# A change to a kernel

A Trainium2 kernel in raw Bass. Each change is traced through the code before it is run; then its result is given, and at the end why.

## The inputs

From the reference program:

~~~python
kernel_name = 'mk_flamingo_gated_d1_seqx_r4_53f67a'
~~~

The reference program's inputs, by name, type and shape:

~~~text
x: float32 [4, 512, 512]
itok_BxS_13_99985: int32 [4, 512]
ctx_2048: float32 [4, 512, 512]
g_xattn: float32 [1]
g_ffn: float32 [1]
L0_ffn_Wr: float32 [512, 8]
L0_ffn_br: float32 [8]
L0_ffn_Wd: float32 [8, 512, 16]
L0_ffn_bd: float32 [8, 16]
L0_ffn_Wu: float32 [8, 16, 512]
L0_ffn_bu: float32 [8, 512]
~~~

## The kernel

This version passes the check below. Parts that the changes do not touch are left out, as marked.

~~~python
import numpy as np
import concourse.bass as bass
from concourse import mybir
from contextlib import ExitStack
def kernel_body(
    nc: bass.Bass,
    x: bass.AP,
    tok: bass.AP,
    ctx_w: bass.AP,
    g_xattn: bass.AP,
    g_ffn: bass.AP,
    Wr: bass.AP,
    br: bass.AP,
    Wd: bass.AP,
    bd: bass.AP,
    Wu: bass.AP,
    bu: bass.AP,
    out: bass.AP,
):
    fp32, fp16 = mybir.dt.float32, mybir.dt.float16
    i32, u32 = mybir.dt.int32, mybir.dt.uint32
    ALU = mybir.AluOpType
    ACT = mybir.ActivationFunctionType
    AX = mybir.AxisListType
    P = 128
    B, S, D = x.shape
    N = B * S
    E = ctx_w.shape[0]
    KC = D // P
    C = N // P
    T = N // P
    NP = T + E - 1
    LATE = E - 1
    VOCAB = 25000
    PER_EXPERT = VOCAB // E
    EF, _, R = Wd.shape
    ER = EF * R
    HC = ER + EF
    BONUS = 3.0 * (1.0 - min(1 / 1250, 1.0))
    EPS = 1e-5
    WK = 10
    PK = 15
    SB = 127 + 63 + WK
    ONE_EXP = float(1 << 23)
# ... lines 45 to 47 left out
    with ctx:
        def sb(name, shape, dt=fp32):
            return ctx.enter_context(nc.sbuf_tensor(name, shape, dt))
        def pb(name, shape, dt=fp32):
            return ctx.enter_context(nc.psum_tensor(name, shape, dt))
        def sem(name):
            return ctx.enter_context(nc.semaphore(name))
        ident = sb("ident", [P, P])
        before = sb("before", [P, P])
# ... lines 57 to 59 left out
        pair_no = sb("pair_no", [P, NP])
# ... lines 61 to 69 left out
        end_slot = sb("end_slot", [P, E])
# ... lines 71 to 79 left out
        hot_slot = sb("hot_slot", [P, C, P], fp16)
        is_tile = sb("is_tile", [P, C, T])
        hot_tile = sb("hot_tile", [P, C, T], fp16)
        hot_pair = sb("hot_pair", [P, C, NP], fp16)
        rows_of = sb("rows_of", [P, T], u32)
        in_pair = sb("in_pair", [P, NP])
        start_i = sb("start_i", [P, E - 1], i32)
        start_f = sb("start_f", [P, E - 1])
        first_pair = sb("first_pair", [P, E - 1])
# ... lines 89 to 92 left out
        pair_tile_i = sb("pair_tile_i", [P, NP], i32)
# ... lines 94 to 130 left out
        Q = 32
# ... lines 132 to 145 left out
        xs = sb("xs", [P, 2 * T, D])
        x1 = xs[:, T:2 * T, :]
        st1 = sb("st1", [P, 6])
        mv1 = sb("mv1", [P, 2])
# ... lines 150 to 182 left out
        ps_hT = pb("ps_hT", [P, KC, P])
        ps_a = pb("ps_a", [P, D])
        ps_pT = pb("ps_pT", [P, KC, P])
        ps_y = pb("ps_y", [P, D])
        ps_h2T = pb("ps_h2T", [P, KC, P])
        ps_hid = pb("ps_hid", [P, D])
        ps_wT = pb("ps_wT", [P, KC, P])
        ps_o = pb("ps_o", [P, D])
# ... lines 191 to 197 left out
        s_route = sem("s_route")
        s_counts = sem("s_counts")
        s_rows_mm = sem("s_rows_mm")
# ... lines 201 to 203 left out
        s_expert = sem("s_expert")
# ... lines 205 to 208 left out
        s_topall = sem("s_topall")
# ... lines 210 to 214 left out
        s_wlo = sem("s_wlo")
# ... lines 216 to 221 left out
        x_in = sem("x_in")
        stats1 = sem("stats1")
        aggr1 = sem("aggr1")
        rstd1 = sem("rstd1")
# ... lines 226 to 262 left out
        def some(n, off, i):
            return 0 <= i + off < n
        def pipeline(eng, step, first, pairs, tiles):
            def work(i):
                return ([(some(NP, off, i), i + off == 0) for off in pairs]
                        + [(some(T, off, i), i + off == 0) for off in tiles])
            end = max(NP - min(pairs), T - min(tiles))
            while first < end:
                last = first + 1
                while last < end and work(last) == work(first):
                    last += 1
                if last == first + 1:
                    step(first, first)
                else:
                    with eng.Fori(first, last) as i:
                        step(i, first)
                first = last
        def col(k):
            return bass.ds(k, 1)
        def flat(row):
            return row.rearrange("p o d -> p (o d)")
        def wait_last(eng, done, k):
            if not (isinstance(k, int) and k == 0):
                eng.wait_ge(done, k)
        AHEAD = 4
        w_banks = [[ps_pT, ps_y, ps_wT, ps_o], [ps_h2T, ps_wT, ps_o, ps_y],
                   [ps_y, ps_h2T, ps_wT, ps_o], [ps_h2T, ps_wT, ps_o, ps_hid]]
        def w_bank(e, kc):
            bank = w_banks[e][kc]
            return bank[:, :, :].rearrange("p c q -> p (c q)") if len(bank.shape) == 3 else bank[:, :]
        def last_in_bank(e, kc):
            before_it = [n + 1 for n in range(e * KC + kc)
                         if w_banks[n // KC][n % KC] is w_banks[e][kc]]
            return before_it[-1] if before_it else 0
        ACT_SQ = [KC] * (E - 1) + [0]
        GROUPS = [(0, 1), (1, 2), (2, 4)]
        group_of = [n for n, (e0, e1) in enumerate(GROUPS) for _ in range(e0, e1)]
        act_sq_until = [sum(ACT_SQ[:e + 1]) for e in range(E)]
        @block.sync
        def _(sp):
            sp.dma_start(tok_i[:, :], tok.rearrange("b (q c) -> (b q) c", c=C)).then_inc(s_tok, 16)
            for e in range(E):
                sp.dma_start(w_nat[:, e, :, :], ctx_w[e, :, :].rearrange("(c p) k -> p c k", p=P))\
                  .then_inc(s_wload[e], 16)
            sp.dma_start(gates_in[:, 0:1], g_xattn.rearrange("(a n) -> a n", a=1).to_broadcast([P, 1])).then_inc(s_small, 16)
            sp.dma_start(gates_in[:, 1:2], g_ffn.rearrange("(a n) -> a n", a=1).to_broadcast([P, 1])).then_inc(s_small, 16)
            sp.dma_start(b_in[:, 0:ER], bd.rearrange("(a e) r -> a (e r)", a=1).to_broadcast([P, ER])).then_inc(s_small, 16)
            sp.dma_start(b_in[:, ER:HC], br.rearrange("(a e) -> a e", a=1).to_broadcast([P, EF])).then_inc(s_small, 16)
            sp.dma_start(wr_nat[:, :, :], Wr.rearrange("(p c) e -> p c e", c=KC)).then_inc(s_small, 16)
            sp.dma_start(wd_nat[:, :, :, :], Wd.rearrange("e (p c) r -> p e (c r)", c=KC)).then_inc(s_small, 16)
            sp.dma_start(wu_nat[:, :], Wu.rearrange("e r d -> (e r) d")).then_inc(s_small, 16)
            sp.wait_ge(s_const, 2)
            for n in range(3):
                sp.dma_start(bu_nat[n * Q:n * Q + EF, :], bu[:, :]).then_inc(s_small, 16)
            for t in range(T):
                sp.wait_ge(s_gather[t], 16)
                sp.sem_inc(x_in, 1)
            sp.wait_ge(s_scatter, 16 * T)
        @block.gpsimd
        def _(pool):
            g = nc.gpsimd
            g.memset(neg_half[:, :], -0.5).then_inc(s_pool, 1)
            g.memset(before[:, :], 1.0).then_inc(s_pool, 1)
            g.memset(ident[:, :], 0.0).then_inc(s_pool, 1)
            g.memset(ones[:, :], 1.0)
            pool.wait_ge(s_pool, 3)
            g.affine_select(out=ident[:, :], in_=ident[:, :], compare_op=ALU.not_equal, fill=1.0,
                            base=0, pattern=[[-1, P]], channel_multiplier=1)
            g.affine_select(out=before[:, :], in_=before[:, :], compare_op=ALU.is_gt, fill=0.0,
                            base=0, pattern=[[1, P]], channel_multiplier=-1)
            g.iota(row_id1[:, :], pattern=[[1, C]], base=1, channel_multiplier=C,
                   allow_small_or_imprecise_dtypes=True)
            g.iota(pair_no[:, :], pattern=[[1, NP]], base=0, channel_multiplier=0,
                   allow_small_or_imprecise_dtypes=True)
            g.iota(slot_no[:, :], pattern=[[1, P]], base=0, channel_multiplier=0,
                   allow_small_or_imprecise_dtypes=True).then_inc(s_const, 1)
            g.memset(bu_nat[:, :], 0.0)
            g.memset(w_rep[:, :, :], 0.0)
            g.memset(sq_parts[:, :], 0.0).then_inc(s_const, 1)
            pool.wait_ge(s_gather_rows, 1)
            def gather(t):
                if t < T:
                    g.indirect_dma_start(
                        out=xs[:, t, :], out_offset=None, in_=x_rows[:, :],
                        in_offset=bass.IndirectOffsetOnAxis(ap=rows_of[:, t:t + 1], axis=0),
                    ).then_inc(s_gather[t], 16)
            for t in range(AHEAD):
                gather(t)
            steps = [0]
            def then(ins):
                steps[0] += 1
                ins.then_inc(rs_step, 1)
                pool.wait_ge(rs_step, steps[0])
            def rstd(n, mv, k, done):
                then(g.tensor_scalar(ve[:, n, k:k + 1], mv[:, 1:2], EPS, None, ALU.add))
                then(g.tensor_tensor(rs[:, n, k:k + 1], ve[:, n, k:k + 1], neg_half[:, :], ALU.pow))
                g.tensor_scalar(mrs[:, n, k:k + 1], mv[:, 0:1], -1.0, rs[:, n, k:k + 1],
                                ALU.mult, ALU.mult).then_inc(done, 1)
            for i in range(-3, T + LATE + 3):
                if some(T, 3, i):
                    pool.wait_ge(aggr1, i + 4)
                    rstd(0, mv1, i + 3, rstd1)
                gather(i + 3 + AHEAD)
                k = i - 1 - LATE
                if 0 <= k < T:
                    pool.wait_ge(aggr2, k + 1)
                    rstd(1, mv2, k, rstd2)
                k = i - 3 - LATE
                if 0 <= k < T:
                    pool.wait_ge(out_done, k + 1)
                    g.indirect_dma_start(
                        out=out_rows[:, :],
                        out_offset=bass.IndirectOffsetOnAxis(ap=rows_of[:, k:k + 1], axis=0),
                        in_=x1[:, k, :], in_offset=None,
                    ).then_inc(s_scatter, 16)
        @block.tensor
        def _(pe):
            mm, tr = nc.tensor.matmul, nc.tensor.transpose
            def w_blocks(e):
                pe.wait_ge(s_wload[e], 16)
                for kc in range(KC):
                    if last_in_bank(e, kc):
                        pe.wait_ge(s_wlo, last_in_bank(e, kc))
                    for c in range(KC):
                        last = tr(w_bank(e, kc)[:, c * P:(c + 1) * P],
                                  w_nat[:, e, c, kc * P:(kc + 1) * P], ident[:, :])
                    last.then_inc(s_wT, 1)
            def top_norms(n):
                e0, e1 = GROUPS[n]
                pe.wait_ge(s_partsq, n + 1)
                if n:
                    pe.wait_ge(s_scale, n)
                for e in range(e0, e1):
                    last = tr(ps_hid[0:1, (e - e0) * P:(e - e0 + 1) * P], part_sq[:, e:e + 1], ident[:, :])
                last.then_inc(s_sqT, 1)
                pe.wait_ge(s_topsq, n + 1)
                mm(ps_hid[:, 2 * P:2 * P + e1 - e0], ones[0:1, :], top_sq[:, e0:e1],
                   start=True, stop=True).then_inc(s_topall, 1)
            pe.wait_ge(s_const, 1)
            pe.wait_ge(s_counts, 1)
            mm(ps_hid[:, 0:E], before[:, :], per_row[:, :], start=True, stop=True)
            mm(ps_hid[:, E:2 * E], ones[:, :], per_row[:, :], start=True, stop=True).then_inc(s_rows_mm, 1)
            w_blocks(0)
            pe.wait_ge(s_hot, 1)
            for c in range(C):
                last = mm(ps_hT[:, 0, 0:T], hot_slot[:, c, :], hot_tile[:, c, :],
                          start=(c == 0), stop=(c == C - 1))
            last.then_inc(s_rows_mm, 1)
            top_norms(0)
            pe.wait_ge(s_hot_pair, 1)
            for c in range(C):
                last = mm(ps_hT[:, 1, 0:NP], hot_slot[:, c, :], hot_pair[:, c, :],
                          start=(c == 0), stop=(c == C - 1))
            last.then_inc(s_rows_mm, 1)
            w_blocks(1)
            top_norms(1)
            def split_product(ps, lhs_hi, lhs_lo, e):
                for kc in range(KC):
                    hi = w_hi[:, bass.ds(e, 1), kc, :].rearrange("p e n -> p (e n)")
                    lo = w_lo[:, bass.ds(e, 1), kc, :].rearrange("p e n -> p (e n)")
                    mm(ps[:, :], lhs_hi[:, kc, :], hi, start=(kc == 0), stop=False)
                    mm(ps[:, :], lhs_hi[:, kc, :], lo, start=False, stop=False)
                    last = mm(ps[:, :], lhs_lo[:, kc, :], hi, start=False, stop=(kc == KC - 1))
                return last
            def expert_of(k):
                return pe.value_load(expert_i[0:1, col(k)], min_val=0, max_val=E - 1)
            def step(i, i0):
                e_last = expert_of(i - 1) if some(NP, -1, i0) else None
                e_now = expert_of(i) if some(NP, 0, i0) else None
                if some(T, -3 - LATE, i0):
                    k = i - 3 - LATE
                    pe.wait_ge(h2T_lo_done, k + 1)
                    wait_last(pe, hid_done, k)
                    for c in range(KC):
                        mm(ps_hid[:, 0:HC], h2T_hi[:, c, :], w_in_hi[:, c, :], start=(c == 0), stop=False)
                        mm(ps_hid[:, 0:HC], h2T_hi[:, c, :], w_in_lo[:, c, :], start=False, stop=False)
                        last = mm(ps_hid[:, 0:HC], h2T_lo[:, c, :], w_in_hi[:, c, :],
                                  start=False, stop=(c == KC - 1))
                    last.then_inc(hid_mm, 1)
                if some(T, -4 - LATE, i0):
                    k = i - 4 - LATE
                    pe.wait_ge(wtT_lo_done, k + 1)
                    wait_last(pe, out_done, k)
                    mm(ps_o[:, :], wtT_hi[:, :], wu_hi[:, :], start=True, stop=False)
                    mm(ps_o[:, :], wtT_hi[:, :], wu_lo[:, :], start=False, stop=False)
                    mm(ps_o[:, :], wtT_lo[:, :], wu_hi[:, :], start=False, stop=False)
                    mm(ps_o[:, :], gwT[:, :], bu3[:, :], start=False, stop=True).then_inc(o_mm, 1)
                if some(NP, -1, i0):
                    k = i - 1
                    pe.wait_ge(prod_done, k + 1)
                    for c in range(KC):
                        last = tr(ps_pT[:, c, :], prod[:, c * P:(c + 1) * P], ident[:, :])
                    last.then_inc(pT_done, 1)
                if some(NP, 0, i0):
                    k = i
                    if isinstance(i, int) and i < E:
                        pe.wait_ge(s_wlo, (i + 1) * KC)
                    pe.wait_ge(hT_lo_done, k + 1)
                    split_product(ps_a, hT_hi, hT_lo, e_now).then_inc(a_done, 1)
                if some(NP, 1, i0):
                    k = i + 1
                    pe.wait_ge(normed1, k + 1)
                    for c in range(KC):
                        last = tr(ps_hT[:, c, :], h[:, c * P:(c + 1) * P], ident[:, :])
                    last.then_inc(hT_done, 1)
                if some(T, -2 - LATE, i0):
                    k = i - 2 - LATE
                    pe.wait_ge(normed2, k + 1)
                    for c in range(KC):
                        last = tr(ps_h2T[:, c, :], h2[:, c, :], ident[:, :])
                    last.then_inc(h2T_done, 1)
                if some(T, -3 - LATE, i0):
                    k = i - 3 - LATE
                    pe.wait_ge(weighted_done, k + 1)
                    wait_last(pe, wtT_lo_done, k)
                    tr(ps_wT[:, 0, :], weighted[:, :], ident[:, :])
                    tr(ps_wT[0:Q3, 1, :], w_rep[:, :, :].rearrange("p a q -> p (a q)"),
                       ident[:, :]).then_inc(wtT_done, 1)
                if some(NP, -1, i0):
                    k = i - 1
                    pe.wait_ge(pT_lo_done, k + 1)
                    wait_last(pe, x1_done, k)
                    if isinstance(k, int) and k == 0:
                        pe.wait_ge(s_wlo, 2 * KC + 1)
                    split_product(ps_y, pT_hi, pT_lo, e_last).then_inc(y_done, 1)
            pe.wait_ge(s_expert, 1)
            step(-1, -1)
            step(0, 0)
            top_norms(2)
            w_blocks(2)
            step(1, 1)
            pe.wait_ge(s_scale, len(GROUPS))
            w_blocks(3)
            step(2, 2)
            pe.wait_ge(s_ffn_part, 1)
            pe.wait_ge(s_wlo, E * KC)
            mm(ps_hid[:, 0:2], ones[:, :], ffn_parts[:, :], start=True, stop=True).then_inc(s_ffn_tot, 1)
            step(3, 3)
            step(4, 4)
            step(5, 5)
            pe.wait_ge(s_ffn_w, 1)
            pipeline(pe, step, 6, (-1, 0, 1), (-2 - LATE, -3 - LATE, -4 - LATE))
        @block.scalar
        def _(act):
            a = nc.scalar.activation
            def square_sums(e):
                act.wait_ge(s_wload[e], 16)
                for c in range(ACT_SQ[e]):
                    n = 1 + (act_sq_until[e - 1] if e else 0) + c
                    act.wait_ge(s_sq, n)
                    a(sq_act[:, :], w_nat[:, e, c, :], ACT.Square,
                      accum_out=row_sq[:, e, c:c + 1]).then_inc(s_sq, 1)
            def high_parts(e):
                act.wait_ge(s_scale, group_of[e] + 1)
                for kc in range(KC):
                    act.wait_ge(s_wT, e * KC + kc + 1)
                    a(w_hi[:, e, kc, :], w_bank(e, kc), ACT.Copy, scale=s_w[:, e:e + 1]).then_inc(s_whi, 1)
            def ffn_squares():
                act.wait_ge(s_small, 16 * 10)
# ... lines 522 to 532 left out
            def ffn_high_parts():
                act.wait_ge(s_ffn_scale, 2)
                a(w_in_hi[:, :, 0:ER].rearrange("p c (e r) -> p e c r", r=R), wd_nat[:, :, :, :],
                  ACT.Copy, scale=s_ffn[:, 0:1])
                a(w_in_hi[:, :, ER:HC], wr_nat[:, :, :], ACT.Copy, scale=s_ffn[:, 0:1])
                a(wu_hi[:, :], wu_nat[:, :], ACT.Copy, scale=s_ffn[:, 1:2])
                a(bu3[:, :], bu_nat[:, :], ACT.Copy, scale=s_ffn[0:Q3, 1:2]).then_inc(s_ffn_hi, 1)
            def step(i, i0):
                if some(NP, -1, i0):
                    k = i - 1
                    act.wait_ge(pT_done, k + 1)
                    wait_last(act, y_done, k)
                    a(pT_hi[:, :, :], ps_pT[:, :, :], ACT.Copy).then_inc(pT_hi_done, 1)
                if some(T, -3 - LATE, i0):
                    k = i - 3 - LATE
                    act.wait_ge(gap_done, k + 1)
                    a(half_tanh[:, :], gap[:, :], ACT.Tanh, scale=half_inv[:, :]).then_inc(tanh_done, 1)
                if some(T, -2 - LATE, i0):
                    k = i - 2 - LATE
                    act.wait_ge(rstd2, k + 1)
                    wait_last(act, h2T_done, k)
                    a(h2[:, :, :], x1[:, col(k), :].rearrange("p o (q c) -> p c (o q)", c=KC),
                      ACT.Identity, bias=mrs[:, 1, col(k)], scale=rs[:, 1, col(k)]).then_inc(normed2, 1)
                if some(NP, 0, i0):
                    k = i
                    act.wait_ge(a_done, k + 1)
                    a(silu[:, :], ps_a[:, :], ACT.Silu, scale=inv_t[:, col(k)]).then_inc(silu_done, 1)
                if some(NP, 1, i0):
                    k = i + 1
                    act.wait_ge(hT_done, k + 1)
                    wait_last(act, a_done, k)
                    a(hT_hi[:, :, :], ps_hT[:, :, :], ACT.Copy).then_inc(hT_hi_done, 1)
                if some(T, -2 - LATE, i0):
                    k = i - 2 - LATE
                    act.wait_ge(h2T_done, k + 1)
                    wait_last(act, hid_mm, k)
                    a(h2T_hi[:, :, :], ps_h2T[:, :, :], ACT.Copy).then_inc(h2T_hi_done, 1)
                if some(T, -3 - LATE, i0):
                    k = i - 3 - LATE
                    act.wait_ge(wtT_done, k + 1)
                    wait_last(act, o_mm, k)
                    a(wtT_hi[:, :], ps_wT[:, 0, :], ACT.Copy)
                    a(gwT[:, :], ps_wT[0:Q3, 1, :], ACT.Copy).then_inc(wtT_hi_done, 1)
                if some(NP, 2, i0):
                    k = i + 2
                    tile = act.value_load(pair_tile_i[0:1, col(k)], min_val=0, max_val=T - 1)
                    act.wait_ge(rstd1, k + 1 if some(T, 2, i0) else T)
                    wait_last(act, hT_done, k)
                    a(h[:, :], flat(xs[:, col(tile), :]), ACT.Identity,
                      bias=mrs[:, 0, col(tile)], scale=rs[:, 0, col(tile)]).then_inc(normed1, 1)
            act.wait_ge(s_pool, 1)
            a(sq_act[0:1, 0:1], neg_half[0:1, :], ACT.Silu).then_inc(s_sq, 1)
            act.wait_ge(s_sq, 1)
            square_sums(0)
            square_sums(1)
            high_parts(0)
            high_parts(1)
            act.wait_ge(s_expert, 1)
            step(-2, -2)
            act.wait_ge(s_small, 16 * 10)
            a(gates[:, :], gates_in[:, :], ACT.Tanh).then_inc(s_gates, 1)
            step(-1, -1)
            square_sums(2)
            act.wait_ge(s_tables, 1)
            step(0, 0)
            high_parts(2)
            step(1, 1)
            high_parts(3)
            act.wait_ge(s_tables, 2)
            step(2, 2)
            ffn_squares()
            step(3, 3)
            ffn_high_parts()
            pipeline(act, step, 4, (-1, 0, 1, 2), (2, -2 - LATE, -3 - LATE))
        @block.vector
        def _(dve):
            v = nc.vector
            steps = [0]
            def then(ins):
                steps[0] += 1
                ins.then_inc(s_route, 1)
                dve.wait_ge(s_route, steps[0])
# ... lines 615 to 619 left out
            for e in range(1, E):
                last = v.tensor_scalar(ge[:, e, :], tok_i[:, :], float(e * PER_EXPERT), None, ALU.is_ge)
            then(last)
            then(v.tensor_tensor(member[:, :, :], ge[:, 0:E, :], ge[:, 1:E + 1, :], ALU.subtract))
            v.reduce_sum(per_row[:, :], member[:, :, :], axis=AX.X).then_inc(s_counts, 1)
            then(v.tensor_tensor_scan(run[:, :], member[:, :, :].rearrange("p e c -> p (e c)"),
                                      zeros[:, :], 0.0, ALU.add, ALU.add))
            then(v.tensor_copy(prev_end[:, 1:E],
                               run[:, :].rearrange("p (e c) -> p e c", c=C)[:, 0:E - 1, C - 1]))
            then(v.reduce_sum(token_e[:, :], ge[:, 1:E, :].rearrange("p e c -> p c e"), axis=AX.X))
            dve.wait_ge(s_const, 1)
            v.tensor_copy(slot_no16[:, :], slot_no[:, :])
            dve.wait_ge(s_rows_mm, 1)
            totals = ps_hid[:, E:2 * E]
            then(v.scalar_tensor_tensor(shift[:, :], ps_hid[:, 0:E], -1.0, prev_end[:, :],
                                        ALU.add, ALU.subtract))
            then(v.tensor_tensor(shift[:, :], shift[:, :], totals, ALU.subtract))
            then(v.tensor_tensor_scan(end_slot[:, :], totals, zeros[:, 0:E], 0.0, ALU.add, ALU.add))
            then(v.tensor_tensor(shift[:, :], shift[:, :], end_slot[:, :], ALU.add))
            then(v.tensor_tensor(cand[:, :, :], run[:, :].rearrange("p (e c) -> p e c", c=C),
                                 shift[:, :].unsqueeze(2).to_broadcast([P, E, C]), ALU.add))
            then(v.tensor_tensor(cand[:, :, :], cand[:, :, :], member[:, :, :], ALU.mult))
            then(v.reduce_sum(slot1[:, :], cand[:, :, :].rearrange("p e c -> p c e"), axis=AX.X))
            then(v.tensor_copy(slot_i[:, :], slot1[:, :]))
            v.tensor_scalar(tile_i[:, :], slot_i[:, :], 7, None, ALU.logical_shift_right)
            then(v.tensor_scalar(in_tile_i[:, :], slot_i[:, :], P - 1, None, ALU.bitwise_and))
            v.tensor_copy(tile_f[:, :], tile_i[:, :])
            then(v.tensor_copy(in_tile_f[:, :], in_tile_i[:, :]))
            v.tensor_tensor(hot_slot[:, :, :], in_tile_f[:, :].unsqueeze(2).to_broadcast([P, C, P]),
                            slot_no16[:, :].unsqueeze(1).to_broadcast([P, C, P]), ALU.is_equal)
            then(v.tensor_tensor(is_tile[:, :, :], tile_f[:, :].unsqueeze(2).to_broadcast([P, C, T]),
                                 pair_no[:, 0:T].unsqueeze(1).to_broadcast([P, C, T]), ALU.is_equal))
            v.tensor_tensor(hot_tile[:, :, :], is_tile[:, :, :],
                            row_id1[:, :].unsqueeze(2).to_broadcast([P, C, T]),
                            ALU.mult).then_inc(s_hot, 1)
            then(v.tensor_tensor(pair_f[:, :], tile_f[:, :], token_e[:, :], ALU.add))
            def square_sums(e):
                dve.wait_ge(s_wload[e], 16)
                for c in range(ACT_SQ[e], KC):
                    then(v.tensor_tensor_reduce(
                        out=sq_dve[:, :], in0=w_nat[:, e, c, :], in1=w_nat[:, e, c, :], scale=1.0,
                        scalar=0.0, op0=ALU.mult, op1=ALU.add, accum_out=row_sq[:, e, c:c + 1]))
            def top_rows(n):
                e0, e1 = GROUPS[n]
                dve.wait_ge(s_sq, 1 + act_sq_until[e1 - 1])
                v.reduce_max(part_sq[:, e0:e1], row_sq[:, e0:e1, :], axis=AX.X).then_inc(s_partsq, 1)
            def scales(n):
                e0, e1 = GROUPS[n]
                dve.wait_ge(s_sqT, n + 1)
                for e in range(e0, e1):
                    last = v.reduce_max(top_sq[:, e:e + 1], ps_hid[0:1, (e - e0) * P:(e - e0 + 1) * P],
                                        axis=AX.X)
                last.then_inc(s_topsq, 1)
                dve.wait_ge(s_topall, n + 1)
                then(v.tensor_copy(top_all[:, e0:e1], ps_hid[:, 2 * P:2 * P + e1 - e0]))
                then(v.tensor_scalar(half_exp[:, e0:e1], top_all[:, e0:e1].bitcast(i32), 24, None,
                                     ALU.logical_shift_right))
                v.tensor_scalar(scale_w[:, e0:e1], half_exp[:, e0:e1], -ONE_EXP, SB * ONE_EXP,
                                ALU.mult, ALU.add).then_inc(s_scale, 1)
            def low_parts(e, blocks=range(KC)):
                for kc in blocks:
                    dve.wait_ge(s_whi, e * KC + kc + 1)
                    v.scalar_tensor_tensor(w_lo[:, e, kc, :], w_bank(e, kc), s_w[:, e:e + 1],
                                           w_hi[:, e, kc, :],
                                           ALU.mult, ALU.subtract).then_inc(s_wlo, 1)
            def row_numbers():
                dve.wait_ge(s_rows_mm, 2)
                v.tensor_scalar(rows_of[:, :], ps_hT[:, 0, 0:T], -1.0, None, ALU.add)\
                 .then_inc(s_gather_rows, 1)
            def hot_pairs():
                v.tensor_tensor(hot_pair[:, :, :], pair_f[:, :].unsqueeze(2).to_broadcast([P, C, NP]),
                                pair_no[:, :].unsqueeze(1).to_broadcast([P, C, NP]),
                                ALU.is_equal).then_inc(s_hot_pair, 1)
            def pairs():
                then(v.tensor_copy(start_i[:, :], end_slot[:, 0:E - 1]))
                then(v.tensor_scalar(start_i[:, :], start_i[:, :], 7, None, ALU.logical_shift_right))
                then(v.tensor_copy(start_f[:, :], start_i[:, :]))
                then(v.tensor_tensor(first_pair[:, :], start_f[:, :], pair_no[:, 1:E], ALU.add))
                for e in range(E - 1):
                    last = v.tensor_scalar(past[:, e, :], pair_no[:, :], first_pair[:, e:e + 1], None, ALU.is_ge)
                then(last)
                then(v.reduce_sum(expert_f[:, :], past[:, :, :].rearrange("p e t -> p t e"), axis=AX.X))
                then(v.tensor_tensor(pair_tile[:, :], pair_no[:, :], expert_f[:, :], ALU.subtract))
                then(v.tensor_scalar(pair_tile[:, :], pair_tile[:, :], float(T - 1), None, ALU.min))
                v.tensor_copy(pair_tile_i[:, :], pair_tile[:, :])
                v.memset(again[:, 0:1], 0.0)
                then(v.tensor_tensor(again[:, 1:NP], pair_tile[:, 1:NP], pair_tile[:, 0:NP - 1], ALU.is_equal))
                then(v.scalar_tensor_tensor(source_f[:, :], again[:, :], float(T), pair_tile[:, :],
                                            ALU.mult, ALU.add))
                v.tensor_copy(source_i[:, :], source_f[:, :])
                dve.wait_ge(s_rows_mm, 3)
                then(v.tensor_copy(in_pair[:, :], ps_hT[:, 1, 0:NP]))
                v.tensor_copy(expert_i[:, :], expert_f[:, :]).then_inc(s_expert, 1)
                dve.wait_ge(s_expert, 1)
            def tables(p0, p1):
                cols, seen = slice(p0, p1), min(p1, E)
                then(v.tensor_copy(half_exp_f[:, 0:seen], half_exp[:, 0:seen]))
                for e in range(seen):
                    last = v.tensor_scalar(exp_of[:, e, cols], expert_f[:, cols], float(e),
                                           half_exp_f[:, e:e + 1], ALU.is_equal, ALU.mult)
                then(last)
                then(v.reduce_sum(exp_t[:, cols], exp_of[:, 0:seen, cols].rearrange("p e t -> p t e"),
                                  axis=AX.X))
                v.tensor_scalar(prod_bits[:, cols], exp_t[:, cols], -ONE_EXP, (SB - PK) * ONE_EXP,
                                ALU.mult, ALU.add)
                then(v.tensor_scalar(inv_bits[:, cols], exp_t[:, cols], ONE_EXP, (254 - SB) * ONE_EXP,
                                     ALU.mult, ALU.add))
                then(v.tensor_tensor(inv2[:, cols], inv_t[:, cols], inv_t[:, cols], ALU.mult))
                then(v.tensor_tensor(inv3[:, cols], inv2[:, cols], inv_t[:, cols], ALU.mult))
                if p0 == 0:
                    dve.wait_ge(s_gates, 1)
                    v.tensor_scalar(b_in[:, ER:HC], b_in[:, ER:HC], BONUS, None, ALU.add)\
                     .then_inc(s_ffn_scale, 1)
                then(v.tensor_scalar(y_all[:, cols], inv3[:, cols], gates[:, 0:1], 2.0 ** PK, ALU.mult,
                                     ALU.mult))
                v.tensor_tensor(y_t[:, cols], y_all[:, cols], in_pair[:, cols],
                                ALU.mult).then_inc(s_tables, 1)
            def ffn_scales():
                dve.wait_ge(s_ffn_sq, 5)
                then(v.reduce_sum(ffn_parts[:, 0:1], sq_parts[:, 0:3], axis=AX.X))
                then(v.tensor_scalar(ffn_parts[0:1, 0:1], ffn_parts[0:1, 0:1], 1.0, None, ALU.add))
                v.reduce_sum(ffn_parts[:, 1:2], sq_parts[:, 3:5], axis=AX.X).then_inc(s_ffn_part, 1)
                dve.wait_ge(s_ffn_tot, 1)
                then(v.tensor_copy(ffn_tot[:, :], ps_hid[:, 0:2]))
                then(v.tensor_scalar(ffn_half[:, :], ffn_tot[:, :].bitcast(i32), 24, None,
                                     ALU.logical_shift_right))
                then(v.tensor_scalar(ffn_inv_bits[:, :], ffn_half[:, :], ONE_EXP, (254 - SB) * ONE_EXP,
                                     ALU.mult, ALU.add))
                then(v.tensor_scalar(ffn_bits[:, :], ffn_half[:, :], -ONE_EXP, SB * ONE_EXP,
                                     ALU.mult, ALU.add))
                then(v.tensor_tensor(inv_both[:, :], s_ffn_inv[:, 0:1], s_ffn_inv[:, 1:2], ALU.mult))
                then(v.tensor_tensor(out_coef[:, :], inv_both[:, :], gates[:, 1:2], ALU.mult))
                v.tensor_scalar(half_inv[:, :], s_ffn_inv[:, 0:1], 0.5, None, ALU.mult)\
                 .then_inc(s_ffn_scale, 1)
            def ffn_low_parts():
                v.tensor_scalar(b_s[:, :], b_in[:, :], s_ffn[:, 0:1], None, ALU.mult)
                dve.wait_ge(s_ffn_hi, 1)
                for c in range(KC):
                    v.scalar_tensor_tensor(w_in_lo[:, c, 0:ER].rearrange("p (e r) -> p e r", r=R),
                                           wd_nat[:, :, c, :], s_ffn[:, 0:1],
                                           w_in_hi[:, c, 0:ER].rearrange("p (e r) -> p e r", r=R),
                                           ALU.mult, ALU.subtract)
                v.scalar_tensor_tensor(w_in_lo[:, :, ER:HC], wr_nat[:, :, :], s_ffn[:, 0:1],
                                       w_in_hi[:, :, ER:HC], ALU.mult, ALU.subtract)
                v.scalar_tensor_tensor(wu_lo[:, :], wu_nat[:, :], s_ffn[:, 1:2], wu_hi[:, :],
                                       ALU.mult, ALU.subtract)
                low = slice(2 * Q, 2 * Q + EF)
                v.scalar_tensor_tensor(bu3[low, :], bu_nat[low, :], s_ffn[low, 1:2], bu3[low, :],
                                       ALU.mult, ALU.subtract).then_inc(s_ffn_w, 1)
            def gate(n):
                v.memset(gate_cell[:, n:n + 1], 0.0)
            def step(i, i0):
                if some(NP, -1, i0):
                    k = i - 1
                    dve.wait_ge(pT_hi_done, k + 1)
                    v.tensor_tensor(pT_lo[:, :, :], ps_pT[:, :, :], pT_hi[:, :, :],
                                    ALU.subtract).then_inc(pT_lo_done, 1)
                if some(T, -3 - LATE, i0):
# ... lines 778 to 781 left out
                    v.scalar_tensor_tensor(w8[:, :], half_dif[:, :], half_tanh[:, :], half_sum[:, :],
                                           ALU.mult, ALU.add).then_inc(w8_done, 1)
                    dve.wait_ge(w8_done, k + 1)
                    v.scalar_tensor_tensor(
                        weighted[:, :].rearrange("p (e r) -> p e r", r=R),
                        hid[:, 0:ER].rearrange("p (e r) -> p e r", r=R), 0.0,
                        w8[:, :].unsqueeze(2).to_broadcast([P, EF, R]), ALU.max, ALU.mult)
                    v.tensor_scalar(w_rep[:, :, 0:EF], w8[:, :].unsqueeze(1).to_broadcast([P, 3, EF]),
                                    s_ffn[:, 0:1], None, ALU.mult).then_inc(weighted_done, 1)
                if some(T, 3, i0):
                    k = i + 3
                    dve.wait_ge(x_in, k + 1)
                    wait_last(dve, aggr1, k)
                    gate(0)
                    v.bn_stats(st1[:, :], xs[:, col(k), :].rearrange("p o d -> p (o d)")).then_inc(stats1, 1)
                    dve.wait_ge(stats1, k + 1)
                    wait_last(dve, rstd1, k)
                    gate(1)
                    v.bn_aggr(mv1[:, :], st1[:, :]).then_inc(aggr1, 1)
                if some(NP, 0, i0):
                    k = i
                    dve.wait_ge(silu_done, k + 1)
                    v.scalar_tensor_tensor(prod[:, :], ps_a[:, :], prod_t[:, col(k)], silu[:, :],
                                           ALU.mult, ALU.mult).then_inc(prod_done, 1)
                if some(NP, 1, i0):
                    k = i + 1
                    dve.wait_ge(hT_hi_done, k + 1)
                    v.tensor_tensor(hT_lo[:, :, :], ps_hT[:, :, :], hT_hi[:, :, :],
                                    ALU.subtract).then_inc(hT_lo_done, 1)
                if some(T, -2 - LATE, i0):
                    k = i - 2 - LATE
                    dve.wait_ge(h2T_hi_done, k + 1)
                    v.tensor_tensor(h2T_lo[:, :, :], ps_h2T[:, :, :], h2T_hi[:, :, :],
                                    ALU.subtract).then_inc(h2T_lo_done, 1)
                if some(T, -3 - LATE, i0):
                    k = i - 3 - LATE
                    dve.wait_ge(wtT_hi_done, k + 1)
                    v.tensor_tensor(wtT_lo[:, :], ps_wT[:, 0, :], wtT_hi[:, :], ALU.subtract)
                    v.tensor_tensor(gwT[Q:Q + EF, :], ps_wT[Q:Q + EF, 1, :], gwT[Q:Q + EF, :],
                                    ALU.subtract).then_inc(wtT_lo_done, 1)
                if some(NP, -1, i0):
# ... lines 823 to 827 left out
                    v.scalar_tensor_tensor(flat(x1[:, col(tile), :]), ps_y[:, :], y_t[:, col(k)],
                                           flat(xs[:, col(source), :]),
                                           ALU.mult, ALU.add).then_inc(x1_done, 1)
                if some(T, -1 - LATE, i0):
                    k = i - 1 - LATE
                    dve.wait_ge(x1_done, i)
                    wait_last(dve, aggr2, k)
                    gate(2)
                    v.bn_stats(st2[:, :], flat(x1[:, col(k), :])).then_inc(stats2, 1)
                    dve.wait_ge(stats2, k + 1)
                    wait_last(dve, rstd2, k)
                    gate(3)
                    v.bn_aggr(mv2[:, :], st2[:, :]).then_inc(aggr2, 1)
                if some(T, -2 - LATE, i0):
                    k = i - 2 - LATE
                    dve.wait_ge(hid_mm, k + 1)
                    wait_last(dve, weighted_done, k)
                    v.tensor_tensor(hid[:, :], ps_hid[:, 0:HC], b_s[:, :], ALU.add).then_inc(hid_done, 1)
                    dve.wait_ge(hid_done, k + 1)
                    gate(4)
                    v.max(top8[:, :], hid[:, ER:HC]).then_inc(top_done, 1)
                    dve.wait_ge(top_done, k + 1)
# ... lines 850 to 858 left out
                    dve.wait_ge(halves_done, k + 1)
                    v.tensor_tensor(half_sum[:, :], half_first[:, :], half_second[:, :], ALU.add)
                    v.tensor_tensor(half_dif[:, :], half_first[:, :], half_second[:, :],
                                    ALU.subtract).then_inc(mix_done, 1)
                if some(T, -3 - LATE, i0):
                    k = i - 3 - LATE
                    row = flat(x1[:, col(k), :])
                    dve.wait_ge(o_mm, k + 1)
                    v.scalar_tensor_tensor(row, ps_o[:, :], out_coef[:, :], row,
                                           ALU.mult, ALU.add).then_inc(out_done, 1)
            top_rows(0)
            row_numbers()
            hot_pairs()
            scales(0)
            top_rows(1)
            pairs()
            low_parts(0, range(0, 2))
            step(-3, -3)
            low_parts(0, range(2, KC))
            scales(1)
            step(-2, -2)
            low_parts(1, range(0, 2))
            tables(0, 2)
            step(-1, -1)
            low_parts(1, range(2, KC))
            square_sums(3)
            top_rows(2)
            step(0, 0)
            scales(2)
            low_parts(2)
            step(1, 1)
            tables(2, NP)
            low_parts(3)
            step(2, 2)
            ffn_scales()
            step(3, 3)
            ffn_low_parts()
            pipeline(dve, step, 4, (-1, 0, 1), (3, -1 - LATE, -2 - LATE, -3 - LATE))
_INS = ['x', 'itok_BxS_13_99985', 'ctx_2048', 'g_xattn', 'g_ffn', 'L0_ffn_Wr', 'L0_ffn_br',
        'L0_ffn_Wd', 'L0_ffn_bd', 'L0_ffn_Wu', 'L0_ffn_bu']
_OUTS = [((4, 512, 512), 'float32')]
def kernel(**inputs):
    import numpy as _np
    import concourse.bacc as _bacc
    from concourse import mybir as _mybir
    from concourse.bass_utils import run_bass_kernel_spmd as _run
    nc = _bacc.Bacc("TRN2", target_bir_lowering=False, num_devices=1)
    arrays, args = {}, []
    for name in _INS:
        a = _np.ascontiguousarray(inputs[name])
        arrays[f"in_{name}_dram"] = a
        args.append(nc.dram_tensor(f"in_{name}_dram", a.shape, _mybir.dt.from_np(a.dtype), kind="ExternalInput").ap())
    for i, (shape, dtype) in enumerate(_OUTS):
        dt = _mybir.dt.from_np(_np.dtype(dtype))
        args.append(nc.dram_tensor(f"out_{i}_dram", shape, dt, kind="ExternalOutput").ap())
# ... lines 914 to 918 left out
~~~

## The check

Each version is built for the chip and then run in the instruction-level simulator with its race detector on. The run must end, and the outputs must be finite and agree with the reference within bounds. A version can fail by a data race, a semaphore race, a deadlock, NaN or inf, wrong values, a read of memory that it has not written, or a refusal by the build. The simulator fills memory that was never written with NaN and refuses most reads of bytes that still belong to an earlier tile.

## Change 1, to the kernel above

~~~diff
--- before.py
+++ after.py
@@ -274,8 +274,12 @@
                 if last == first + 1:
                     step(first, first)
                 else:
-                    with eng.Fori(first, last) as i:
-                        step(i, first)
+                    odd = (last - first) % 2
+                    if odd:
+                        step(first, first)
+                    with eng.Fori(0, (last - first) // 2) as n:
+                        step(n * 2 + (first + odd), first)
+                        step(n * 2 + (first + odd + 1), first)
                 first = last
         def col(k):
             return bass.ds(k, 1)
@@ -285,7 +289,7 @@
             if not (isinstance(k, int) and k == 0):
                 eng.wait_ge(done, k)
         AHEAD = 4
-        w_banks = [[ps_pT, ps_y, ps_wT, ps_o], [ps_h2T, ps_wT, ps_o, ps_y],
+        w_banks = [[ps_pT, ps_y, ps_wT, ps_o], [ps_h2T, ps_pT, ps_y, ps_wT],
                    [ps_y, ps_h2T, ps_wT, ps_o], [ps_h2T, ps_wT, ps_o, ps_hid]]
         def w_bank(e, kc):
             bank = w_banks[e][kc]
@@ -294,16 +298,18 @@
             before_it = [n + 1 for n in range(e * KC + kc)
                          if w_banks[n // KC][n % KC] is w_banks[e][kc]]
             return before_it[-1] if before_it else 0
-        ACT_SQ = [KC] * (E - 1) + [0]
-        GROUPS = [(0, 1), (1, 2), (2, 4)]
+        ACT_SQ = [KC] * E
+        GROUPS = [(e, e + 1) for e in range(E)]
         group_of = [n for n, (e0, e1) in enumerate(GROUPS) for _ in range(e0, e1)]
         act_sq_until = [sum(ACT_SQ[:e + 1]) for e in range(E)]
         @block.sync
         def _(sp):
             sp.dma_start(tok_i[:, :], tok.rearrange("b (q c) -> (b q) c", c=C)).then_inc(s_tok, 16)
-            for e in range(E):
+            def load_weights(e):
                 sp.dma_start(w_nat[:, e, :, :], ctx_w[e, :, :].rearrange("(c p) k -> p c k", p=P))\
                   .then_inc(s_wload[e], 16)
+            load_weights(0)
+            load_weights(1)
             sp.dma_start(gates_in[:, 0:1], g_xattn.rearrange("(a n) -> a n", a=1).to_broadcast([P, 1])).then_inc(s_small, 16)
             sp.dma_start(gates_in[:, 1:2], g_ffn.rearrange("(a n) -> a n", a=1).to_broadcast([P, 1])).then_inc(s_small, 16)
             sp.dma_start(b_in[:, 0:ER], bd.rearrange("(a e) r -> a (e r)", a=1).to_broadcast([P, ER])).then_inc(s_small, 16)
@@ -317,6 +323,9 @@
             for t in range(T):
                 sp.wait_ge(s_gather[t], 16)
                 sp.sem_inc(x_in, 1)
+                if t == 0:
+                    load_weights(2)
+                    load_weights(3)
             sp.wait_ge(s_scatter, 16 * T)
         @block.gpsimd
         def _(pool):
@@ -378,9 +387,9 @@
         @block.tensor
         def _(pe):
             mm, tr = nc.tensor.matmul, nc.tensor.transpose
-            def w_blocks(e):
+            def w_blocks(e, blocks=range(KC)):
                 pe.wait_ge(s_wload[e], 16)
-                for kc in range(KC):
+                for kc in blocks:
                     if last_in_bank(e, kc):
                         pe.wait_ge(s_wlo, last_in_bank(e, kc))
                     for c in range(KC):
@@ -411,10 +420,10 @@
             top_norms(0)
             pe.wait_ge(s_hot_pair, 1)
             for c in range(C):
-                last = mm(ps_hT[:, 1, 0:NP], hot_slot[:, c, :], hot_pair[:, c, :],
+                last = mm(ps_hid[:, 3 * P:3 * P + NP], hot_slot[:, c, :], hot_pair[:, c, :],
                           start=(c == 0), stop=(c == C - 1))
             last.then_inc(s_rows_mm, 1)
-            w_blocks(1)
+            w_blocks(1, range(0, 1))
             top_norms(1)
             def split_product(ps, lhs_hi, lhs_lo, e):
                 for kc in range(KC):
@@ -485,19 +494,20 @@
                     if isinstance(k, int) and k == 0:
                         pe.wait_ge(s_wlo, 2 * KC + 1)
                     split_product(ps_y, pT_hi, pT_lo, e_last).then_inc(y_done, 1)
+            step(-1, -1)
+            w_blocks(1, range(1, KC))
             pe.wait_ge(s_expert, 1)
-            step(-1, -1)
             step(0, 0)
             top_norms(2)
             w_blocks(2)
             step(1, 1)
+            top_norms(3)
             pe.wait_ge(s_scale, len(GROUPS))
             w_blocks(3)
             step(2, 2)
+            step(3, 3)
             pe.wait_ge(s_ffn_part, 1)
-            pe.wait_ge(s_wlo, E * KC)
             mm(ps_hid[:, 0:2], ones[:, :], ffn_parts[:, :], start=True, stop=True).then_inc(s_ffn_tot, 1)
-            step(3, 3)
             step(4, 4)
             step(5, 5)
             pe.wait_ge(s_ffn_w, 1)
@@ -575,7 +585,8 @@
                     a(gwT[:, :], ps_wT[0:Q3, 1, :], ACT.Copy).then_inc(wtT_hi_done, 1)
                 if some(NP, 2, i0):
                     k = i + 2
-                    tile = act.value_load(pair_tile_i[0:1, col(k)], min_val=0, max_val=T - 1)
+                    tile = (0 if isinstance(k, int) and k == 0 else
+                            act.value_load(pair_tile_i[0:1, col(k)], min_val=0, max_val=T - 1))
                     act.wait_ge(rstd1, k + 1 if some(T, 2, i0) else T)
                     wait_last(act, hT_done, k)
                     a(h[:, :], flat(xs[:, col(tile), :]), ACT.Identity,
@@ -586,17 +597,18 @@
             square_sums(0)
             square_sums(1)
             high_parts(0)
+            step(-2, -2)
+            act.wait_ge(s_expert, 1)
+            step(-1, -1)
             high_parts(1)
-            act.wait_ge(s_expert, 1)
-            step(-2, -2)
             act.wait_ge(s_small, 16 * 10)
             a(gates[:, :], gates_in[:, :], ACT.Tanh).then_inc(s_gates, 1)
-            step(-1, -1)
             square_sums(2)
             act.wait_ge(s_tables, 1)
             step(0, 0)
             high_parts(2)
             step(1, 1)
+            square_sums(3)
             high_parts(3)
             act.wait_ge(s_tables, 2)
             step(2, 2)
@@ -635,10 +647,14 @@
                                         ALU.add, ALU.subtract))
             then(v.tensor_tensor(shift[:, :], shift[:, :], totals, ALU.subtract))
             then(v.tensor_tensor_scan(end_slot[:, :], totals, zeros[:, 0:E], 0.0, ALU.add, ALU.add))
+            v.tensor_copy(start_i[:, :], end_slot[:, 0:E - 1])
             then(v.tensor_tensor(shift[:, :], shift[:, :], end_slot[:, :], ALU.add))
+            v.tensor_scalar(start_i[:, :], start_i[:, :], 7, None, ALU.logical_shift_right)
             then(v.tensor_tensor(cand[:, :, :], run[:, :].rearrange("p (e c) -> p e c", c=C),
                                  shift[:, :].unsqueeze(2).to_broadcast([P, E, C]), ALU.add))
+            v.tensor_copy(start_f[:, :], start_i[:, :])
             then(v.tensor_tensor(cand[:, :, :], cand[:, :, :], member[:, :, :], ALU.mult))
+            v.tensor_tensor(first_pair[:, :], start_f[:, :], pair_no[:, 1:E], ALU.add)
             then(v.reduce_sum(slot1[:, :], cand[:, :, :].rearrange("p e c -> p c e"), axis=AX.X))
             then(v.tensor_copy(slot_i[:, :], slot1[:, :]))
             v.tensor_scalar(tile_i[:, :], slot_i[:, :], 7, None, ALU.logical_shift_right)
@@ -691,10 +707,6 @@
                                 pair_no[:, :].unsqueeze(1).to_broadcast([P, C, NP]),
                                 ALU.is_equal).then_inc(s_hot_pair, 1)
             def pairs():
-                then(v.tensor_copy(start_i[:, :], end_slot[:, 0:E - 1]))
-                then(v.tensor_scalar(start_i[:, :], start_i[:, :], 7, None, ALU.logical_shift_right))
-                then(v.tensor_copy(start_f[:, :], start_i[:, :]))
-                then(v.tensor_tensor(first_pair[:, :], start_f[:, :], pair_no[:, 1:E], ALU.add))
                 for e in range(E - 1):
                     last = v.tensor_scalar(past[:, e, :], pair_no[:, :], first_pair[:, e:e + 1], None, ALU.is_ge)
                 then(last)
@@ -708,7 +720,7 @@
                                             ALU.mult, ALU.add))
                 v.tensor_copy(source_i[:, :], source_f[:, :])
                 dve.wait_ge(s_rows_mm, 3)
-                then(v.tensor_copy(in_pair[:, :], ps_hT[:, 1, 0:NP]))
+                then(v.tensor_copy(in_pair[:, :], ps_hid[:, 3 * P:3 * P + NP]))
                 v.tensor_copy(expert_i[:, :], expert_f[:, :]).then_inc(s_expert, 1)
                 dve.wait_ge(s_expert, 1)
             def tables(p0, p1):
@@ -788,16 +800,6 @@
                         w8[:, :].unsqueeze(2).to_broadcast([P, EF, R]), ALU.max, ALU.mult)
                     v.tensor_scalar(w_rep[:, :, 0:EF], w8[:, :].unsqueeze(1).to_broadcast([P, 3, EF]),
                                     s_ffn[:, 0:1], None, ALU.mult).then_inc(weighted_done, 1)
-                if some(T, 3, i0):
-                    k = i + 3
-                    dve.wait_ge(x_in, k + 1)
-                    wait_last(dve, aggr1, k)
-                    gate(0)
-                    v.bn_stats(st1[:, :], xs[:, col(k), :].rearrange("p o d -> p (o d)")).then_inc(stats1, 1)
-                    dve.wait_ge(stats1, k + 1)
-                    wait_last(dve, rstd1, k)
-                    gate(1)
-                    v.bn_aggr(mv1[:, :], st1[:, :]).then_inc(aggr1, 1)
                 if some(NP, 0, i0):
                     k = i
                     dve.wait_ge(silu_done, k + 1)
@@ -866,34 +868,45 @@
                     dve.wait_ge(o_mm, k + 1)
                     v.scalar_tensor_tensor(row, ps_o[:, :], out_coef[:, :], row,
                                            ALU.mult, ALU.add).then_inc(out_done, 1)
+                if some(T, 3, i0):
+                    k = i + 3
+                    dve.wait_ge(x_in, k + 1)
+                    wait_last(dve, aggr1, k)
+                    gate(0)
+                    v.bn_stats(st1[:, :], xs[:, col(k), :].rearrange("p o d -> p (o d)")).then_inc(stats1, 1)
+                    dve.wait_ge(stats1, k + 1)
+                    wait_last(dve, rstd1, k)
+                    gate(1)
+                    v.bn_aggr(mv1[:, :], st1[:, :]).then_inc(aggr1, 1)
             top_rows(0)
             row_numbers()
             hot_pairs()
             scales(0)
             top_rows(1)
             pairs()
+            step(-3, -3)
             low_parts(0, range(0, 2))
-            step(-3, -3)
+            step(-2, -2)
             low_parts(0, range(2, KC))
             scales(1)
-            step(-2, -2)
-            low_parts(1, range(0, 2))
+            step(-1, -1)
+            low_parts(1)
             tables(0, 2)
-            step(-1, -1)
-            low_parts(1, range(2, KC))
-            square_sums(3)
             top_rows(2)
             step(0, 0)
             scales(2)
             low_parts(2)
             step(1, 1)
+            top_rows(3)
+            scales(3)
             tables(2, NP)
             low_parts(3)
             step(2, 2)
+            step(3, 3)
             ffn_scales()
-            step(3, 3)
+            step(4, 4)
             ffn_low_parts()
-            pipeline(dve, step, 4, (-1, 0, 1), (3, -1 - LATE, -2 - LATE, -3 - LATE))
+            pipeline(dve, step, 5, (-1, 0, 1), (3, -1 - LATE, -2 - LATE, -3 - LATE))
 _INS = ['x', 'itok_BxS_13_99985', 'ctx_2048', 'g_xattn', 'g_ffn', 'L0_ffn_Wr', 'L0_ffn_br',
         'L0_ffn_Wd', 'L0_ffn_bd', 'L0_ffn_Wu', 'L0_ffn_bu']
 _OUTS = [((4, 512, 512), 'float32')]
~~~

### Trace

1. The hunks in order:
- `pipeline`: loops unrolled by two.
- `w_banks[1]` becomes h2T, pT, y, wT.
- `ACT_SQ` becomes all KC, and `GROUPS` becomes four singles.
- SP issues loads 2 and 3 after `s_gather[0]`.
- `w_blocks` takes a block range.
- The pair product moves from `ps_hT[:, 1, 0:NP]` to `ps_hid[:, 3P:3P+NP]`; w_blocks(1) is split around step(-1).
- PE `s_expert` moves after step(-1), top_norms(3) is added, `s_wlo >= E*KC` is removed, and the ffn product goes after step(3).
- ACT: tile 0 is constant for k=0; high_parts(1) and the steps are reordered; square_sums(3) is added.
- DVE: the start_i/start_f/first_pair chain is interleaved, in_pair reads `ps_hid`, the stats block goes to the end of step, and the prologue is reordered.

2. Sizes: N=2048, D=512, so KC=4, C=T=16, E=4, NP=19, LATE=3. Every PSUM tensor holds 512 fp32 values per partition, one 2 KiB bank, eight in all.

3. Pipeline. For a run of length L, the odd case issues step(first) as an integer, then L//2 trips of first+odd+2n and the next. With L=3 this gives first, first+1, first+2. `work` splits off the k=0 steps, so `wait_last` skips only a true zero. Coverage is exact. Each body still reaches its `wait_ge` with k+1. Closed.

4. Weight banks. `last_in_bank` gives (1,0)=0, (1,1)=1, (1,2)=2, (1,3)=3; (2,0)=7, (2,1)=5, (2,2)=8, (2,3)=4; (3,0)=10, (3,1)=11, (3,2)=12, (3,3)=0. Does the first `tr(ps_pT...)` in step(1) overwrite block (1,1), which needs s_wlo 6? w_blocks(2) has already waited for 7. For ps_y, `s_wlo, 2 * KC + 1` is 9, which covers (2,0). Block (3,3) in ps_hid follows `s_scale` 4, after the top_all copy. Closed.

5. Removed `s_wlo, E * KC`. The ffn product writes ps_hid, which holds block (3,3). PE step(3) is now ahead of it, with i=3 < E, and waits `s_wlo, (i + 1) * KC` = 16. That line closes it.

6. DVE routing. `v.tensor_copy(start_i...)` is followed by a `then(shift)`, so its reader is one instruction and one wait later. The shift, start_f and first_pair steps each have such a `then` between them. The queue is strict FIFO, and the Trainium skill's VectorE page says an intervening op or a semaphore removes the stale read. pair_no is covered by `s_const` 1. `past` reads first_pair much later. Closed.

7. Deadlock, by prologue.
- DVE pairs needs s_rows_mm 3, which PE gives without further DVE work beyond scales(0).
- DVE step(-3) gives aggr1 1, Pool rstd1 1, ACT step(-2) normed1 1.
- low_parts(0) needs s_whi 4, given before ACT step(-2).
- PE top_norms(1) waits s_topsq 2, from scales(1), which needs no later PE work than s_sqT 2 and s_topall 2.
- PE step(-1) then gives hT_done 1; ACT step(-1) gives hT_hi_done 1; DVE step(-1) goes on.
- high_parts(1) needs s_scale 2 and s_wT 8; PE gives the rest after s_wlo 3. No cycle.

8. Later prologue. top_rows(2) needs s_sq 13, from square_sums(2), which needs load 2, issued after gather 0. top_rows(3) needs s_sq 17, given after ACT step(1), whose rstd1 4 comes from DVE step(0). ffn_scales follows DVE step(3), and ACT runs ffn_squares before its step(3). DVE step(4) needs ACT step(4), after ffn_high_parts, freed by s_ffn_scale 2. No cycle. The ffn_squares body is left out.

9. Constant tile 0 in ACT step(-2): rstd1 >= 1 covers mrs and rs of tile 0 and, through the statistics, xs tile 0. The first pair is always tile 0. PE step(-1) calls no `expert_of`. Closed. The moved stats block keeps its x_in, aggr1, stats1 and rstd1 waits.

10. The moved pair product. Is ps_hid idle when it writes columns 384..402? PE ends top_norms(0) with `mm(ps_hid[:, 2 * P:...]).then_inc(s_topall, 1)`, then waits `s_hot_pair, 1`. DVE issues hot_pairs() before scales(0), so that count is already met by the time s_topall is raised. PE starts sixteen products into ps_hid. DVE meanwhile passes `dve.wait_ge(s_topall, n + 1)` and runs `tensor_copy(top_all..., ps_hid[:, 2 * P:...])`. No wait orders this read before the products; s_scale 1 is awaited only in top_norms(1). Bytes differ (column 256 against 384 on), but bank and all four quadrants are the same. The Trainium skill's PSUM page makes a TensorE write beside a VectorE read of one bank × quadrant a collision, even at disjoint columns.

11. The read of that product. DVE, after s_rows_mm 3, copies in_pair from `ps_hid[:, 3 * P:...]`. PE goes on to w_blocks(1, range(0, 1)) and top_norms(1), which wants s_partsq 2 and s_scale 1. Both come from top_rows(1) and scales(0), ahead of pairs(). The transpose into `ps_hid[0:1, 0:P]` can thus meet the in_pair read, again in one bank and quadrant 0. Later ps_hid writes wait for s_topsq 2, after pairs.

12. Does the old placement share this? The pair product wrote the ps_hT bank; its earlier reader, row_numbers, precedes hot_pairs, so `s_hot_pair` closed it. In top_norms, `if n: pe.wait_ge(s_scale, n)` keeps the new transpose off the bank during the top_all copy, though the bytes differ. The move loses such protection. The values themselves would survive in a byte-only model, since start clears bits and not data.

13. The values, waits and deadlock paths traced otherwise close. The first fault met is the pair product in ps_hid beside the top_all read; the in_pair read against the transpose comes second. The forecast is a PSUM bank conflict, with the remaining doubt being whether disjoint columns are reported.

Verdict before the run: it fails with a data race (chance of passing: 27 in 100).

### Result

The version failed with a data race.

~~~text
PsumBankConflict: PSUM bank conflict (core 0): DVE READ(ps_hid) and the earlier PE WRITE(ps_hid) both use PSUM bank 5, partitions 0-31, and nothing orders them: the earlier instruction is PE instruction #52 and engine DVE is only synchronized with PE instructions through #36.
Prior Instruction I-483 :  PE Matmult out=[dt.float32@ps_hid_set+384:[[512, 128], [1, 19]]] in=[dt.float16@hot_pair_set+285:[[304, 128], [1, 19]], dt.float16@hot_slot_set+1920:[[2048, 128], [1, 128]]] start_tensor_calc=False stop_tensor_calc=True tile_size=(128, 128) tile_position=(0, 0)  update:S[s_rows_mm]++1
Current Instruction I-2992 : DVE TensorCopy wait:S[s_topall]>=1 out=[dt.float32@top_all_set:[[4, 128], [1, 1]]] in=[dt.float32@ps_hid_set+256:[[512, 128], [1, 1]]]  update:S[s_route]++1
~~~

## Trying a fix

Step 10 found it: I-483 is the moved pair product at `ps_hid_set+384`, I-2992 the `top_all` read at +256, bank 5. Restoring `ps_hT` for product and read cures both pairs, those of steps 10 and 11. `s_hot_pair` orders `row_numbers`; `normed1` orders `step(-1)` after the `in_pair` read.

~~~diff
--- before.py
+++ after.py
@@ -421,5 +421,5 @@
             pe.wait_ge(s_hot_pair, 1)
             for c in range(C):
-                last = mm(ps_hid[:, 3 * P:3 * P + NP], hot_slot[:, c, :], hot_pair[:, c, :],
+                last = mm(ps_hT[:, 1, 0:NP], hot_slot[:, c, :], hot_pair[:, c, :],
                           start=(c == 0), stop=(c == C - 1))
             last.then_inc(s_rows_mm, 1)
@@ -721,5 +721,5 @@
                 v.tensor_copy(source_i[:, :], source_f[:, :])
                 dve.wait_ge(s_rows_mm, 3)
-                then(v.tensor_copy(in_pair[:, :], ps_hid[:, 3 * P:3 * P + NP]))
+                then(v.tensor_copy(in_pair[:, :], ps_hT[:, 1, 0:NP]))
                 v.tensor_copy(expert_i[:, :], expert_f[:, :]).then_inc(s_expert, 1)
                 dve.wait_ge(s_expert, 1)
~~~

The product and its read leave `ps_hid`, so neither `top_all` nor `top_norms(1)` meets them. The new risk is PE `step(-1)`, now ahead of the `s_expert` wait; its `normed1` count descends through `rstd1` from `aggr1` in DVE `step(-3)`, after `pairs()`. No semaphore count changes. Other bank reuses recount as ordered; a left-out line or a later fault that the first one hid remains possible. Chance of passing: 86 in 100.

The patched version passed the check.

The pass confirms that the reported conflict is gone and that `step(-1, -1)` ahead of `s_expert` raises none in `ps_hT`; the patched version was not run on a chip. The patch cures the fault, adds no wait, and gives up only the move of the pair product into `ps_hid`. The second pair, the `in_pair` read beside the transpose of `top_norms(1)`, was never reported or tested alone.

## Why change 1 failed

The rule comes from the message and agrees with the PSUM page of the Trainium skill: two engines must not use one bank and quadrant at once, disjoint columns included. In the first kernel the pair product sat in `ps_hT`, with `s_hot_pair` after `row_numbers` and `s_expert` before `step(-1, -1)` guarding it.

A chip would be harmed where the accesses overlap: that page reports an error and mostly wrong data for the reader. Not run.

The trace in hindsight. The forecast was right, and step 10 decided it. One phrase there is too wide: "s_scale 1 is awaited only in top_norms(1)" holds for PE, but ACT also awaits count 1 in `high_parts(0)`. The finding is unchanged, since that wait does not hold PE.

The result settles step 13's doubt: disjoint columns are reported. Step 11's second fault was not named by the run and stays likely. The patched version does not have it, since `in_pair` reads `ps_hT`. The recounts of steps 4, 5 and 8 hold (banks, 16, 13 and 17). Step 8 rested partly on the left-out body of `ffn_squares`.

To carry over. When a matmul result is moved into another PSUM tensor, list every other engine's reads and writes of that bank in the quadrants that the matmul writes, and check that a wait orders each one before or after the matmul, even where the columns are disjoint.
